# A change to a kernel

A Trainium2 kernel in raw Bass for eight cores. Each change is traced through the code before it is run; then its result is given, and at the end why.

## The inputs

The reference program's inputs, by name, type and shape, before any split over the cores:

~~~text
L0_attn_x: float32 [8, 256, 128]
L0_attn_Wq: float32 [16, 64, 128]
L0_attn_Wk: float32 [16, 64, 128]
L0_attn_Wv: float32 [16, 64, 128]
L0_attn_Wo: float32 [128, 1024]
L0_attn_bo: float32 [128]
L0_ffn_Wqkv: float32 [6, 128, 3072]
L0_ffn_q_scale: float32 [6, 64]
L0_ffn_k_scale: float32 [6, 64]
L0_ffn_Wo: float32 [6, 1024, 128]
L0_ffn_ln_g: float32 [6, 128]
L0_ffn_ln_b: float32 [6, 128]
L0_ffn_W1: float32 [6, 128, 682]
L0_ffn_b1: float32 [6, 682]
L0_ffn_W2: float32 [6, 341, 128]
L0_ffn_b2: float32 [6, 128]
L0_c: float32 [8, 128]
L0_wmod: float32 [128, 768]
L1_attn_Wq: float32 [128, 1024]
L1_attn_Wk: float32 [128, 1024]
L1_attn_Wv: float32 [128, 1024]
L1_attn_Wo: float32 [1024, 128]
L1_ffn_w_gate: float32 [352, 128]
L1_ffn_w_up: float32 [352, 128]
L1_ffn_w_down: float32 [128, 352]
L1_c: float32 [8, 128]
L1_wmod: float32 [128, 768]
~~~

## The kernel

This version passes the check below. Parts that the changes do not touch are left out, as marked.

~~~python
from contextlib import ExitStack
import numpy as np
import concourse.bass as bass
from concourse import mybir
ALU = mybir.AluOpType
ACT = mybir.ActivationFunctionType
AX = mybir.AxisListType
F32 = mybir.dt.float32
BF16 = mybir.dt.bfloat16
P = 128
NCORES = 8
S = 256
DH = 64
PAIRS = 8
INNER = PAIRS * P
# ... lines 16 to 22 left out
FIRST = 8
SC0 = float(np.float32(1.0) / np.float32(0.04))
FILL = 1.0e9
# ... lines 26 to 30 left out
HALF = S // 2
# ... lines 32 to 38 left out
        self.e, self.sem, self.base, self.n = e, sem, base, 0
# ... lines 40 to 43 left out
def build(nc, xT, cT, wmod, bo, w0, w1, wl, f1, f2, cols, tabs, mask, mats, wgu, wd, out):
    ctx = ExitStack()
    with ctx:
        def sb(name, shape, dt=F32):
# ... lines 48 to 50 left out
        X = sb("X", [P, S])
        R = sb("R", [P, S])
        H = sb("H", [P, S])
        WB = sb("WB", [P, 4 * INNER])
# ... lines 55 to 57 left out
        XS = sb("XS", [P, 2, 1 + S])
# ... lines 59 to 69 left out
        MOD = sb("MOD", [P, 2, 6])
        MT = sb("MT", [P, 2, 2])
        BO = sb("BO", [P, 1])
        KC = sb("KC", [P, 4])
        xc = sb("xc", [P, S])
        xq = sb("xq", [P, S])
# ... lines 76 to 87 left out
        qkT = sb("qkT", [P, PAIRS, 2, S])
        vb = sb("vb", [P, PAIRS, 2, P])
        mx = sb("mx", [P, 2, 16])
        bm = sb("bm", [P, 2, 16])
        LIM = sb("LIM", [P, 16])
        sm = sb("sm", [P, 2, 16])
        rq = sb("rq", [P, 4, 4])
        nb = sb("nb", [P, 2, 4])
        rs = sb("rs", [P, 2, 16])
# ... lines 97 to 105 left out
        s1 = share(0, 2, 1024)
        pe_ = share(2048, 2, 1024)
        pn = share(4096, 2, 1024)
        pt = lv_[:, :, :, :].rearrange("p l j d -> p (l j d)")[:, 0:8 * S].rearrange(
            "p (a h k n) -> p a h k n", a=2, h=2, k=2)
        ot = sb("ot", [P, 2, S])
# ... lines 112 to 124 left out
        PS = ctx.enter_context(nc.psum_tensor("PS", [P, 8, 512], F32))
# ... lines 126 to 138 left out
        s_cs = sem("s_cs")
# ... lines 140 to 184 left out
        g_qev = sem("g_qev")
        g_vev = sem("g_vev")
        g_sc = sem("g_sc")
        g_d = sem("g_d")
        g_mx = sem("g_mx")
        g_exp = sem("g_exp")
        g_w = sem("g_w")
        g_f = sem("g_f")
        g_dl = sem("g_dl")
        g_cp = sem("g_cp")
# ... lines 195 to 197 left out
        g_ptv = sem("g_ptv")
        g_av = sem("g_av")
        g_oev = sem("g_oev")
        g_wo = sem("g_wo")
        g_res = sem("g_res")
        l_res = sem("l_res")
        n_cen = sem("n_cen")
        n_sq = sem("n_sq")
        n_var = sem("n_var")
        n_ln = sem("n_ln")
        n_rs = sem("n_rs")
        n_xn = sem("n_xn")
        n_h = sem("n_h")
# ... lines 211 to 229 left out
        q_res = sem("q_res")
        COUNTERS = [g_av, g_d, g_exp, g_mx, g_oev, g_pn, g_pta, g_ptv, g_qev, g_qk, g_res, g_sc, g_tp,
# ... lines 232 to 237 stand in the diff
            for _ in range(times):
# ... lines 239 to 268 stand in the diff
            for j in range(2):
                chain(e.tensor_copy(MSKB[:, j, :].rearrange("p (u k) -> p u k", u=4),
                                    MSK[:, 1:2, 0:DH].broadcast_to([P, 4, DH])))
# ... lines 272 to 289 left out
        def rows_pe(e):
            e.wait_ge(n_diag, 1)
            for i in range(2):
                x = e.matmul(PS[:, 7, i * P:(i + 1) * P], MEAN, diag[:, i, :], start=True, stop=True)
            x.then_inc(n_row, 1)
        def rows_act(e):
# ... lines 296 to 322 stand in the diff
                i = e.matmul(PS[:, bank, j:j + 1], WM[:, k, j * P:(j + 1) * P], CE[:, k:k + 1],
                             start=True, stop=True)
            i.then_inc(s_m, 1)
        def mod_dve(e, chain, k, bank, a, b):
            chain(e.tensor_copy(MOD[:, k, a:b], PS[:, bank, a:b]))
            for j in range(a, b):
                g = MOD[:, k, j:j + 1]
                sg, ab = MT[:, 0:1, j // 3], MT[:, 1:2, j // 3]
                if j % 3 == 1:
                    chain(e.tensor_scalar(g, g, 1.0, None, ALU.add))
                if j % 3 == 2:
                    e.tensor_scalar(sg, g, 0.0, 2.0, ALU.is_ge, ALU.mult)
                    chain(e.scalar_tensor_tensor(out=ab, in0=g, scalar=-1.0, in1=g, op0=ALU.mult, op1=ALU.max))
# ... lines 336 to 342 stand in the diff
        WEIGHTS_STEPS = (0, 0, 0, 0, 2, 2, 2, 2, 5, 5, 4, 0, 0, 0, 0, 6)
        WEIGHTS_ABS, WEIGHTS_SIGN = (1, 7), (5, 13)
# ... lines 345 to 353 stand in the diff
        def place(n):
            l, r = divmod(n, 2 * QUADS)
            return l, r // QUADS, r % QUADS
        def rounds(order, after=()):
# ... lines 358 to 364 left out
        B_V, B_ITEM, B_WO, B_FFN = 3, (4, 5), 6, 7
        B_VALUES = B_V - 1, B_V
        def local_pe(e):
            before = dict(values=0, project_v=0, hidden=0)
            def project(n):
                l, j, g = place(n)
# ... lines 371 to 378 stand in the diff
                    e.wait_ge(s_t1, n - 1)
                x = XS[:, l % 2, j * HALF:(j + 1) * HALF]
# ... lines 381 to 385 left out
            def project_v(n):
                l, j, g = place(n)
                if g % 2 == 0:
# ... lines 389 to 391 left out
                    if before["hidden"]:
                        e.wait_ge(f_gu, 3 * before["hidden"])
                    if before["values"]:
                        e.wait_ge(s_oev, before["values"])
# ... lines 396 to 416 left out
            def scores(n):
# ... lines 418 to 431 left out
            def values(n):
                l, j, g = place(n)
                p = n % 2
                e.wait_ge(s_pt, n + 1)
                e.wait_ge(s_vev, n // 2 + 1)
                if n:
                    e.wait_ge(s_oev, n)
                e.wait_ge(s_vev, before["project_v"])
                if before["hidden"]:
                    e.wait_ge(f_gu, 3 * before["hidden"])
                before["values"] += 1
                blocks_ = [(j, b, b * DH + WIN, DH if b < 3 else WIN, b * WIN) for b in range(4)]
                if j:
                    blocks_.append((0, 3, 0, WIN, 0))
                for s, (k, b, a, w, o) in enumerate(blocks_):
                    d = b * 4 * DH + g * DH
                    for c, r, q in HEADS:
                        i = e.matmul(PS[r, B_VALUES[c], o:o + w], lv_[q, l % 2, k, d:d + DH], lpt[q, p, a:a + w],
                                     start=(s == 0), stop=(s == len(blocks_) - 1), skip_group_check=True)
                i.then_inc(s_av, 1)
            def project_out(n):
# ... lines 453 to 458 stand in the diff
                    w = 3 * INNER + (2 * g + c) * P
                    i = e.matmul(PS[:, B_WO, 0:HALF], WL[:, l % 2, w:w + P], ot[:, p, c * HALF:(c + 1) * HALF],
# ... lines 461 to 469 left out
            def variance(f):
                e.wait_ge(f_sq, f + 1)
                e.matmul(PS[:, B_FFN, HALF:2 * HALF], MEAN, c2[:, :], start=True, stop=True).then_inc(f_var, 1)
# ... lines 473 to 481 left out
            def hidden(f):
                l = f // 2
                e.wait_ge(s_vev, before["project_v"])
                if before["values"]:
                    e.wait_ge(s_oev, before["values"])
# ... lines 487 to 497 left out
                m.then_inc(f_y, 1)
# ... lines 499 to 511 stand in the diff
                if t % 2 == 0:
                    e.wait_ge(s_wb[t // 2], 32)
                c = HALVES[0]
# ... lines 515 to 517 left out
                e.matmul(PS[:, B_EARLY[t % 2], 2 * HALF:3 * HALF], H[:, c],
                         WB[:, 2 * INNER + t * P:2 * INNER + (t + 1) * P], start=True, stop=True).then_inc(s_early, 1)
# ... lines 520 to 527 left out
        def local_act(e):
            def squares(n):
# ... lines 530 to 533 left out
                e.activation(sq[:, p, :], PS[:, p, :], ACT.Square).then_inc(s_sq, 1)
            def evac_v(n):
                l, j, g = place(n)
                if g % 2 == 0:
# ... lines 538 to 541 left out
                    e.activation(v[:, :, g // 2 * P:(g // 2 + 1) * P],
                                 PS[:, B_V, :].rearrange("p (b m) -> p b m", b=4), ACT.Copy).then_inc(s_vev, 1)
# ... lines 544 to 570 left out
            def evac(n):
# ... lines 572 to 576 left out
                e.activation(ot[:, p, :].rearrange("p (c n) -> p c n", c=2), PS[:, a:b + 1, 0:HALF],
                             ACT.Copy).then_inc(s_oev, 1)
            def spread(f):
                e.wait_ge(f_cen, f + 1)
                e.activation(c2[:, :], PS[:, B_FFN, 0:HALF], ACT.Square).then_inc(f_sq, 1)
            def deviation(f):
                e.wait_ge(f_var, f + 1)
                e.activation(rstd[:, :], PS[:, B_FFN, HALF:2 * HALF], ACT.Ln, bias=KC[:, 2:3]).then_inc(f_ln, 1)
# ... lines 585 to 588 left out
            def gates(f):
# ... lines 590 to 593 left out
                for i, (o, w) in enumerate(FCH):
                    b = l * NV + C_B1G + i
                    e.activation(ga[0:w, i, :], PS[0:w, B_FFN, i * HALF:(i + 1) * HALF], ACT.Gelu,
# ... lines 597 to 605 stand in the diff
                             PS[:, B_EARLY[t % 2], 0:2 * HALF].rearrange("p (i n) -> p i n", i=2), ACT.Copy)
                e.activation(vb[:, t, 0, :], PS[:, B_EARLY[t % 2], 2 * HALF:3 * HALF], ACT.Copy).then_inc(s_eev, 1)
# ... lines 608 to 620 left out
        def local_dve(e):
# ... lines 622 to 627 left out
            def rotary(n):
# ... lines 629 to 634 left out
                e.tensor_tensor(t1[:, p, :].rearrange("p (i c n) -> p i c n", i=2, c=2),
                                PS[:, p, :].rearrange("p (i c n) -> p i c n", i=2, c=2), table,
                                ALU.mult).then_inc(s_t1, 1)
# ... lines 638 to 649 left out
            def maxima(n):
                p = n % 2
                e.wait_ge(s_sc, n + 1)
                top = PS[:, B_ITEM[n % 2], 4 * DH:4 * DH + 4]
# ... lines 654 to 664 left out
            def turn(n):
# ... lines 666 to 679 left out
            def normed(f):
# ... lines 681 to 683 left out
                e.scalar_tensor_tensor(out=scaled, in0=PS[:, B_FFN, 0:HALF],
                                       scalar=CO[:, l * NV + C_G:l * NV + C_G + 1], in1=rstd[:, :],
                                       op0=ALU.mult, op1=ALU.mult).then_inc(f_n, 1)
                e.wait_ge(f_n, f + 1)
                e.tensor_scalar(hl[:, :], scaled, CO[:, l * NV + C_B:l * NV + C_B + 1], None,
                                ALU.add).then_inc(f_h, 1)
            def gated(f):
                l = f // 2
                e.wait_ge(f_a, f + 1)
                for i, (o, w) in enumerate(FCH):
# ... lines 694 to 697 left out
                    e.scalar_tensor_tensor(out=hg[0:w, i, :], in0=PS[0:w, B_V, i * HALF:(i + 1) * HALF],
                                           scalar=CO[0:w, b:b + 1], in1=ga[0:w, i, :],
                                           op0=ALU.add, op1=ALU.mult).then_inc(f_gu, 1)
# ... lines 701 to 710 left out
            def join(n):
                e.wait_ge(f_out, 2 * DEPTH - 1 + n)
                c = HALVES[n]
# ... lines 714 to 720 stand in the diff
                    e.wait_ge(s_sc, ITEMS)
# ... lines 722 to 731 left out
        def rotary_table(e, l, i):
# ... lines 733 to 735 left out
            e.tensor_scalar(LT[:, l % 2, i, :], TAB[:, i, :], CO[:, c:c + 1], None, ALU.mult).then_inc(s_lt, 1)
        def local_pool(e):
# ... lines 738 to 740 left out
            def rotated(n):
# ... lines 742 to 748 left out
                e.tensor_tensor(x, x, table, ALU.mult).then_inc(s_t2, 1)
            def add(n):
# ... lines 751 to 755 left out
                e.tensor_tensor(qk[:, p, :], t1[:, p, :], rt[:, p, :], ALU.add).then_inc(s_add, 1)
            def divide(n):
# ... lines 758 to 761 left out
                e.tensor_tensor(pn[:, p, 0:256].rearrange("p (g k) -> p g k", g=4),
                                pe_[:, p, 0:256].rearrange("p (g k) -> p g k", g=4),
                                rs[:, p, 0:4].unsqueeze(2).broadcast_to([P, 4, DH]), ALU.mult).then_inc(s_pn, 1)
# ... lines 765 to 771 left out
        def score_bank(k, n, j):
            return 1 + (2 * n + j) % 3 if k else 2 + j
        def new_values(k):
            return PS[:, 0, S:S + P] if k else PS[:, 1, 0:S]
# ... lines 776 to 783 stand in the diff
                    e.wait_ge(s_wb[t // 2], (k + 1) * 16)
                e.wait_ge(g_qev, FIRST + n)
# ... lines 786 to 788 left out
                e.matmul(PS[:, 0, c], WB[:, t * P:(t + 1) * P], H[:, c], start=True, stop=True)
# ... lines 790 to 797 stand in the diff
                if k:
                    e.wait_ge(g_qev, FIRST + n)
                for j in range(k, 2):
                    i = e.matmul(new_values(k)[:, (j - k) * P:(j - k + 1) * P], H[:, j * P:(j + 1) * P],
                                 WB[:, 2 * INNER + t * P:2 * INNER + (t + 1) * P],
# ... lines 803 to 819 stand in the diff
                e.wait_ge(g_pn, FIRST + n + 1)
                e.wait_ge(g_pta, FIRST + n)
# ... lines 822 to 866 stand in the diff
                else:
                    e.activation(qkT[:, t, 0, :], PS[:, 0, 0:S], ACT.Copy, scale=1.0 / FILL)
                    e.activation(qkT[:, t, 1, :], PS[:, 0, S:2 * S], ACT.Copy).then_inc(g_qev, 1)
# ... lines 870 to 879 stand in the diff
                             ACT.Copy).then_inc(g_vev, 1)
            def exps(t, n):
                p = t % 2
                e.wait_ge(g_d if k else g_mx, FIRST + (2 * n + 2 if k else n + 1))
# ... lines 884 to 897 stand in the diff
            def evac_pt(t, n):
# ... lines 899 to 914 stand in the diff
                    e.activation(MOD[:, 1, :], PS[:, 0, 0:6], ACT.Copy).then_inc(s_m, 1)
                if s in WEIGHTS_ABS:
                    quant_act(e, WEIGHTS_ABS.index(s))
# ... lines 918 to 948 stand in the diff
                    e.wait_ge(g_mx, FIRST + n + 1)
# ... lines 950 to 956 stand in the diff
            def weights(t, n):
                p = t % 2
# ... lines 959 to 965 stand in the diff
                                      AX.X, ALU.add))
                chain(e.tensor_tensor_scan(ls[:, p, :], al[:, p, :], sm[:, p, :], 0.0, ALU.mult, ALU.add))
                e.reciprocal(wt[:, p, :], ls[:, p, :]).then_inc(g_w, 1)
                assert chain.n == WGHT[k], chain.n
            def evac_pt(t, n):
                p = t % 2
                if k and t < PAIRS - BY_VECTOR:
# ... lines 973 to 980 stand in the diff
                    e.wait_ge(g_f, FIRST + n - before + 1)
                    e.wait_ge(g_tp, FIRST + n - 1)
                    e.tensor_tensor(pn[:, p, :].rearrange("p (g q) -> p g q", g=16),
# ... lines 984 to 1008 stand in the diff
                    chain(e.tensor_tensor(u[:, :, 0:3], w[:, :, 0:3], a[:, :, 1:4], ALU.mult))
                    for i in (2, 1, 0):
                        j = e.tensor_tensor(w[:, :, i:i + 1], u[:, :, i:i + 1], w[:, :, i + 1:i + 2], ALU.mult)
# ... lines 1012 to 1014 left out
                    e.wait_ge(g_f, FIRST + n - before + 1)
# ... lines 1016 to 1019 left out
                e.tensor_tensor(v[0], v[1], f, ALU.mult).then_inc(g_pn, 1)
            def steps_down(t, n):
                p = t % 2
                e.wait_ge(g_mx, FIRST + n + 1)
                m = mx[:, p, :].rearrange("p (g k) -> p g k", k=4)
                e.tensor_tensor(dl[:, p, :].rearrange("p (g k) -> p g k", k=4)[:, :, 1:4],
                                m[:, :, 0:3], m[:, :, 1:4], ALU.subtract).then_inc(g_dl, 1)
            def besides(s):
# ... lines 1028 to 1031 left out
                    masks_pool(e)
                if s in WEIGHTS_SIGN:
# ... lines 1034 to 1040 stand in the diff
                return WG[:, n, :, :].rearrange("p k n -> p (k n)")
            return (WD, tok[:, 0:P], tok[:, P:S], hid[:, 0, :], hid[:, 1, :])[n - 3][:, :]
# ... lines 1043 to 1055 left out
        def quant_pool(e, n):
# ... lines 1057 to 1060 left out
            e.tensor_tensor(x, x, half, ALU.mult).then_inc(q_sp, 1)
        def quant(e, n, k):
# ... lines 1063 to 1065 left out
            done, before = q_op[p], n // 2 * (OPS - 2)
            if k == 0:
                e.wait_ge(q_abs, n + 1)
                e.tensor_reduce(scale, blocks(mag, n), AX.X, ALU.max).then_inc(done, 1)
            if k == 1:
                e.wait_ge(done, before + 1)
                e.tensor_scalar(scale, scale, 1.0 / 6.0, 1e-12, ALU.mult, ALU.max).then_inc(done, 1)
            if k == 2:
                e.wait_ge(done, before + 2)
                e.tensor_scalar(half, scale, 0.5, None, ALU.mult).then_inc(q_sc, 1)
            if k == 3:
                e.reciprocal(inverse, scale).then_inc(done, 1)
            if k == 4:
                e.wait_ge(done, before + 3)
# ... lines 1080 to 1093 left out
            if k == 13:
                e.wait_ge(done, before + 12)
                e.wait_ge(q_sp, n + 1)
                e.tensor_tensor(job(n), c, sgn[:, p, 0:w], ALU.mult).then_inc(q_q, 1)
        def fp4_pe(e):
# ... lines 1099 to 1107 left out
            for j, c in enumerate(HALVES):
                e.wait_ge(q_q, TOKENS + j + 1)
                e.transpose(PS[:, 7, c], tok[:, c], IDN).then_inc(q_t, 1)
# ... lines 1111 to 1119 left out
            for j in range(2):
# ... lines 1121 to 1128 left out
                for i, (o, w) in enumerate(QCH):
                    x = e.matmul(PS[:, 6 + j, 0:P], WDT[0:w, i, :], h3[0:w, i, j * P:(j + 1) * P],
                                 start=(i == 0), stop=(i == 2))
# ... lines 1132 to 1138 stand in the diff
            e.preload_act_table_set("silu_and_others")
            e.wait_ge(q_t, 1)
            e.activation(WGT[:, :, :], PS[:, 4:6, 0:QI], ACT.Copy).then_inc(q_wt, 1)
# ... lines 1142 to 1144 left out
            e.activation(WDT[0:w, 2, :], PS[0:w, 6, 2 * P:3 * P], ACT.Copy).then_inc(q_wt, 1)
            for j, c in enumerate(HALVES):
                e.wait_ge(q_t, 3 + j)
                e.activation(hT[:, c], PS[:, 7, c], ACT.Copy).then_inc(q_wt, 1)
# ... lines 1149 to 1154 left out
            for j in range(2):
# ... lines 1156 to 1158 left out
                e.activation(h3[0:w, 2, j * P:(j + 1) * P], PS[0:w, j, 2 * P:3 * P], ACT.Copy).then_inc(q_ev, 1)
# ... lines 1160 to 1162 left out
        def fp4_dve(e):
            def multiply(j):
                e.wait_ge(q_gu, 2 * j + 2)
                e.wait_ge(q_silu, j + 1)
                e.tensor_tensor(hid[:, j, :], PS[:, 4 + j, 0:QI], act_[:, j, :], ALU.mult).then_inc(q_mul, 1)
# ... lines 1168 to 1179 left out
            for j, c in enumerate(HALVES):
                e.wait_ge(q_y, j + 1)
                e.scalar_tensor_tensor(out=X[:, c], in0=PS[:, 6 + j, 0:P], scalar=MOD[:, 1, 5:6], in1=X[:, c],
                                       op0=ALU.mult, op1=ALU.add).then_inc(q_res, 1)
        block = ctx.enter_context(nc.Block())
        @block.sync
        def _(e):
            e.dma_start(X[:, :], xT).then_inc(s_x, 16)
# ... lines 1188 to 1212 left out
            e.dma_start(MSK[:, :], mask).then_inc(s_co, 16)
            e.dma_start(WM[:, 1, :], wmod[1]).then_inc(s_wm[1], 16)
# ... lines 1215 to 1221 stand in the diff
                e.wait_ge(s_wo, (l - 1) * 2 * QUADS)
                layer_weights(l)
                e.wait_ge(f_y, (l - 1) * 2)
                ffn_weights(l)
            for j, c in enumerate(HALVES):
                e.wait_ge(q_res, j + 1)
                e.dma_start(out[:, c], X[:, c]).then_inc(s_out, 16)
            e.wait_ge(s_out, 32)
        @block.tensor
        def _(e):
# ... lines 1232 to 1238 left out
            e.wait_ge(s_m, 1)
            mod_pe(e, 0, (0, 1), 2)
# ... lines 1241 to 1256 stand in the diff
            tokens_pe(e)
            fp4_pe(e)
        @block.scalar
        def _(e):
            e.preload_act_table_set("natural_log_exp_and_others")
            e.wait_ge(s_ct, 16)
            e.activation(CE[:, :], CT[:, :], ACT.Exp, scale=-1.0).then_inc(s_c, 1)
            e.wait_ge(s_kc, 1)
# ... lines 1265 to 1275 stand in the diff
            fp4_act(e)
# ... lines 1277 to 1293 left out
        def _(e):
# ... lines 1295 to 1302 left out
            e.tensor_tensor(CE[:, :], CT[:, :], CR[:, :], ALU.mult).then_inc(s_m, 1)
# ... lines 1304 to 1308 left out
            e.wait_ge(s_bo, 16)
# ... lines 1310 to 1319 stand in the diff
def _tables():
    half = np.arange(0, DH, 2, dtype=np.float32)
    inv = (np.float32(1.0) / np.float32(10000.0) ** (half / np.float32(DH))).astype(np.float32)
    tok = np.arange(S, dtype=np.float32)
    freq = np.concatenate([tok[:, None] * inv[None, :]] * 2, -1)
    base = ((half + np.float32(0.4 * DH)) / np.float32(1.4 * DH)).astype(np.float32)
# ... lines 1326 to 1384 left out
~~~

## The check

Each version is built for the chip and then run in the instruction-level simulator with its race detector on. The run must end, and the outputs must be finite and agree with the reference within bounds. A version can fail by a data race, a semaphore race, a deadlock, NaN or inf, wrong values, a read of memory that it has not written, or a refusal by the build. The simulator fills memory that was never written with NaN and refuses most reads of bytes that still belong to an earlier tile. The race detector takes semaphore waits and drains, with what follows from them, as order. Queue order serves between TensorE's matmuls and transposes, except in the row-tile case below; on another engine it does not order a compute instruction's write after an earlier compute instruction's read, whatever the distance. It also counts as data races, when nothing orders them, two engines on one PSUM bank and 32-partition quadrant, reads included; two matmuls from different row tiles of one tiling mode into one bank and quadrant; and two Pool instructions in which different Q7 cores both read or both write the same 16 partitions, the cores being counted from each operand's start partition. A wait on an engine's compute instruction covers its earlier compute instructions. Most reads of SBUF or PSUM bytes last written under another tensor's name are refused, padding included.

## Change 1, to the kernel above

~~~diff
--- before.py
+++ after.py
@@ -232,6 +232,9 @@
                     g_vev, g_vp, g_w, g_wo, g_f]
         MEAN, CENTRE, ONES, IDN, HEADS2 = (MAT[:, i, :] for i in range(5))
         B_LN = 1
+        FOR_LAYERS, FOR_BLOCK = (1, 2), (3, 4)
+        def ln_bank(call):
+            return 6 if call in FOR_LAYERS else B_LN
         B_EARLY = 0, 4
         HALVES = slice(0, HALF), slice(HALF, S)
         def keep_warm(e, bank, times):
@@ -239,30 +242,32 @@
                 e.matmul(PS[:, bank, 0:P], idle[:, :], idle[:, :], start=True, stop=True)
         def ln_centre(e, call, ready, count, c=slice(0, S)):
             e.wait_ge(ready, count)
-            e.matmul(PS[:, B_LN, c], CENTRE, X[:, c], start=True, stop=True).then_inc(n_cen, 1)
+            e.matmul(PS[:, ln_bank(call), c], CENTRE, X[:, c], start=True, stop=True).then_inc(n_cen, 1)
         def ln_variance(e, call, c=slice(0, S)):
             e.wait_ge(n_sq, call + 1)
-            e.matmul(PS[:, B_LN, S + c.start:S + c.stop], MEAN, xq[:, c], start=True, stop=True).then_inc(n_var, 1)
+            e.matmul(PS[:, ln_bank(call), S + c.start:S + c.stop], MEAN, xq[:, c],
+                     start=True, stop=True).then_inc(n_var, 1)
         def ln_square(e, call, c=slice(0, S)):
             e.wait_ge(n_cen, call + 1)
-            e.activation(xq[:, c], PS[:, B_LN, c], ACT.Square).then_inc(n_sq, 1)
+            e.activation(xq[:, c], PS[:, ln_bank(call), c], ACT.Square).then_inc(n_sq, 1)
         def ln_deviation(e, call, c=slice(0, S)):
             e.wait_ge(n_var, call + 1)
-            e.activation(xq[:, c], PS[:, B_LN, S + c.start:S + c.stop], ACT.Ln, bias=KC[:, 2:3]).then_inc(n_ln, 1)
+            e.activation(xq[:, c], PS[:, ln_bank(call), S + c.start:S + c.stop], ACT.Ln,
+                         bias=KC[:, 2:3]).then_inc(n_ln, 1)
             e.wait_ge(n_ln, call + 1)
             e.activation(xq[:, c], xq[:, c], ACT.Exp, scale=-0.5).then_inc(n_rs, 1)
         def ln_apply(e, call, k, scale, offset, c=slice(0, S)):
             g, o = MOD[:, k, scale:scale + 1], MOD[:, k, offset:offset + 1]
             e.wait_ge(n_rs, call + 1)
-            e.scalar_tensor_tensor(out=xc[:, c], in0=PS[:, B_LN, c], scalar=g, in1=xq[:, c],
+            e.scalar_tensor_tensor(out=xc[:, c], in0=PS[:, ln_bank(call), c], scalar=g, in1=xq[:, c],
                                    op0=ALU.mult, op1=ALU.mult).then_inc(n_xn, 1)
             e.wait_ge(n_xn, call + 1)
-            if call != 1:
+            if call not in FOR_LAYERS:
                 e.tensor_scalar(H[:, c], xc[:, c], o, None, ALU.add).then_inc(n_h, 1)
             else:
                 for h in range(2):
                     r = slice(h * DH, (h + 1) * DH)
-                    i = e.tensor_scalar(XS[r, 0, h:h + S], xc[r, :], o[r, :], None, ALU.add)
+                    i = e.tensor_scalar(XS[r, 0, c.start + h:c.stop + h], xc[r, c], o[r, :], None, ALU.add)
                 i.then_inc(n_h, 1)
         def masks_pool(e):
             chain = Chain(e, s_band, 0)
@@ -296,27 +301,27 @@
             e.wait_ge(n_row, 1)
             e.activation(rows[:, :, :], PS[:, 7, 0:2 * P].rearrange("p (i n) -> p i n", i=2), ACT.Copy)
         def tokens_pe(e):
-            e.wait_ge(g_res, FIRST + 2)
+            e.wait_ge(g_res, FIRST + 3)
             for c in HALVES:
                 i = e.matmul(PS[:, B_LN, c], X[:, c], CENTRE, start=True, stop=True)
             i.then_inc(n_cen, 1)
         def tokens_act(e):
-            e.wait_ge(n_cen, 5)
+            e.wait_ge(n_cen, 6)
             for j, c in enumerate(HALVES):
                 i = e.activation(xq[:, c], PS[:, B_LN, c], ACT.Square, accum_out=dev[:, j:j + 1])
             i.then_inc(n_sq, 1)
-            e.wait_ge(n_sq, 5)
+            e.wait_ge(n_sq, 6)
             e.activation(dev[:, :], dev[:, :], ACT.Ln, bias=KC[:, 2:3], scale=1.0 / P).then_inc(n_ln, 1)
-            e.wait_ge(n_ln, 5)
+            e.wait_ge(n_ln, 6)
             e.activation(dev[:, :], dev[:, :], ACT.Exp, scale=-0.5).then_inc(n_rs, 1)
         def tokens_dve(e):
-            e.wait_ge(n_rs, 5)
+            e.wait_ge(n_rs, 6)
             for j, c in enumerate(HALVES):
                 i = e.scalar_tensor_tensor(out=xc[:, c], in0=PS[:, B_LN, c], scalar=dev[:, j:j + 1], in1=rows[:, 0, :],
                                            op0=ALU.mult, op1=ALU.mult)
                 i.then_inc(n_xn, 1)
             for j, c in enumerate(HALVES):
-                e.wait_ge(n_xn, 5 + j)
+                e.wait_ge(n_xn, 6 + j)
                 e.tensor_tensor(tok[:, c], xc[:, c], rows[:, 1, :], ALU.add).then_inc(n_h, 1)
         def mod_pe(e, k, columns, bank):
             for j in columns:
@@ -336,7 +341,15 @@
                     e.tensor_scalar(sg, sg, -1.0, None, ALU.add)
                     chain(e.tensor_scalar(ab, ab, 0.25, None, ALU.max))
                     chain(e.tensor_tensor(g, sg, ab, ALU.mult))
-        NS, LAST = PAIRS, 12
+        NS, LAST = (PAIRS + 1, PAIRS), 12
+        def pair(t):
+            return min(t, PAIRS - 1)
+        def queries(k, t):
+            return HALVES[t - PAIRS + 1] if k == 0 and t >= PAIRS - 1 else slice(0, S)
+        def by_query(k, t, x):
+            x = x.rearrange("p (h j n) -> p h j n", h=2, j=2)
+            c = queries(k, t)
+            return x[:, :, c.start // HALF:c.stop // HALF, :]
         HEADS = [(i // 2, slice(i % 2 * DH, (i % 2 + 1) * DH), slice(i * WIN, (i + 1) * WIN)) for i in range(4)]
         BY_VECTOR = 2
         OPS, BEHIND = 14, 8
@@ -345,9 +358,10 @@
         TABLES, MASKS, MODULATION = (1, 2, 3, 4), 6, 10
         ZEROED = 7
         def steps(e, base, stages, beside=None):
-            for s in range(NS + LAST):
+            items = NS[1 if base else 0]
+            for s in range(items + LAST):
                 for stage, lag in stages:
-                    if 0 <= s - lag < NS:
+                    if 0 <= s - lag < items:
                         stage(s - lag, base + s - lag)
                 if beside is not None:
                     beside(s)
@@ -371,8 +385,8 @@
                 if g == 0:
                     if j == 0:
                         e.wait_ge(s_wl[l % 2], 16 * (l // 2 + 1))
-                    if n == 0:
-                        e.wait_ge(n_h, 2)
+                    if l == 0:
+                        e.wait_ge(n_h, 2 + j)
                     if l:
                         e.wait_ge(f_out, 2 * (l - 1) + j + 1)
                 if n >= 2:
@@ -453,6 +467,8 @@
                 l, j, g = place(n)
                 p = n % 2
                 e.wait_ge(s_oev, n + 1)
+                if n == 0:
+                    e.wait_ge(n_h, 3)
                 if g == 0 and n:
                     e.wait_ge(f_mid, n // QUADS)
                 for c in range(2):
@@ -499,13 +515,13 @@
             def half_centre(n):
                 e.wait_ge(s_t1, ITEMS)
                 keep_warm(e, 0, 20)
-                ln_centre(e, 2, l_res, 1, HALVES[0])
+                ln_centre(e, FOR_BLOCK[0], l_res, 1, HALVES[0])
             def half_variance(n):
                 keep_warm(e, 0, 18)
-                ln_variance(e, 2, HALVES[0])
+                ln_variance(e, FOR_BLOCK[0], HALVES[0])
             def early(t):
                 if t == 0:
-                    e.wait_ge(n_h, 3)
+                    e.wait_ge(n_h, 4)
                     e.wait_ge(s_exp, ITEMS)
                 if t >= 2:
                     e.wait_ge(s_eev, t - 1)
@@ -597,9 +613,9 @@
                                  bias=CO[0:w, b:b + 1]).then_inc(f_ge, 1)
                 e.preload_act_table_set("natural_log_exp_and_others")
             def half_square(n):
-                ln_square(e, 2, HALVES[0])
+                ln_square(e, FOR_BLOCK[0], HALVES[0])
             def half_deviation(n):
-                ln_deviation(e, 2, HALVES[0])
+                ln_deviation(e, FOR_BLOCK[0], HALVES[0])
             def evac_early(t):
                 e.wait_ge(s_early, t + 1)
                 e.activation(qkT[:, t, :, 0:HALF],
@@ -714,7 +730,7 @@
                 e.scalar_tensor_tensor(out=X[:, c], in0=R[:, c], scalar=MOD[:, 0, 5:6], in1=X[:, c],
                                        op0=ALU.mult, op1=ALU.add).then_inc(l_res, 1)
             def half_apply(n):
-                ln_apply(e, 2, 1, 1, 0, HALVES[0])
+                ln_apply(e, FOR_BLOCK[0], 1, 1, 0, HALVES[0])
             def quantize(n):
                 if n == 0:
                     e.wait_ge(s_ssq, ITEMS)
@@ -776,8 +792,11 @@
         def block_pe(e, k):
             new = slice(k * HALF, S)
             def project(t, n):
+                if t == PAIRS:
+                    return
+                n = k * PAIRS + t
                 if t == 0:
-                    e.wait_ge(n_h, 3 * k + 1)
+                    e.wait_ge(n_h, 4 * k + 1)
                     if k:
                         e.wait_ge(s_eev, PAIRS)
                 if t % 2 == 0:
@@ -790,8 +809,11 @@
                 e.matmul(PS[:, 0, S + c.start:2 * S], WB[:, INNER + t * P:INNER + (t + 1) * P], H[:, c],
                          start=True, stop=True).then_inc(g_qk, 1)
             def project_v(t, n):
+                if t == PAIRS:
+                    return
+                n = k * PAIRS + t
                 if t == 0:
-                    e.wait_ge(n_h, 3 * k + 1)
+                    e.wait_ge(n_h, 4 * k + 1)
                 if t % 2 == 0:
                     e.wait_ge(s_wb[t // 2], (k + 1) * 16)
                 e.wait_ge(g_vev, FIRST + n)
@@ -803,17 +825,18 @@
                                  start=True, stop=True)
                 i.then_inc(g_vp, 1)
             def scores(t, n):
-                p = t % 2
+                if t == PAIRS:
+                    return
                 if n == 0:
                     e.wait_ge(s_pz, ZEROED)
-                e.wait_ge(g_qev, FIRST + n + 1)
+                e.wait_ge(g_qev, FIRST + k * PAIRS + t + 1)
                 e.wait_ge(g_d, FIRST + 2 * n - k)
                 for j in range(2):
                     for h in range(2):
                         r = slice(h * DH, (h + 1) * DH)
-                        i = e.matmul(PS[:, score_bank(k, n, h), j * S:(j + 1) * S], qkT[r, t, 0, j * P:(j + 1) * P],
+                        i = e.matmul(PS[:, score_bank(k, t, h), j * S:(j + 1) * S], qkT[r, t, 0, j * P:(j + 1) * P],
                                      qkT[r, t, 1, :], start=True, stop=True)
-                        if j:
+                        if j or queries(k, t).stop == HALF:
                             i.then_inc(g_sc, 1)
             def turn(t, n):
                 p = t % 2
@@ -822,45 +845,49 @@
                 e.wait_ge(g_ptv, FIRST + n)
                 for h in range(2):
                     for kt in range(2):
-                        for j in range(2):
-                            o = kt * S + j * P
-                            c = (2 * h + j) * S + kt * P
-                            i = e.transpose(PS[:, 4 + h, o:o + P], pn[:, p, c:c + P], IDN)
+                        for a in range(queries(k, t).start, queries(k, t).stop, P):
+                            c = (2 * h + a // P) * S + kt * P
+                            i = e.transpose(PS[:, 4 + h, kt * S + a:kt * S + a + P], pn[:, p, c:c + P], IDN)
                 i.then_inc(g_tp, 1)
             def values(t, n):
                 p = t % 2
                 e.wait_ge(g_pta, FIRST + n + 1)
                 e.wait_ge(g_ptv, FIRST + n + 1)
                 e.wait_ge(g_oev, FIRST + n)
+                c = queries(k, t)
                 for h in range(2):
                     for kt in range(2):
-                        i = e.matmul(PS[h * DH:(h + 1) * DH, 6, 0:S],
-                                     vb[:, t, kt, h * DH:(h + 1) * DH], pt[:, p, h, kt, :],
+                        i = e.matmul(PS[h * DH:(h + 1) * DH, 6, c],
+                                     vb[:, pair(t), kt, h * DH:(h + 1) * DH], pt[:, p, h, kt, c],
                                      start=(kt == 0), stop=(kt == 1), skip_group_check=True)
                 i.then_inc(g_av, 1)
             def project_out(t, n):
                 p = t % 2
                 e.wait_ge(g_oev, FIRST + n + 1)
                 if t == 0:
-                    e.wait_ge(g_res, FIRST + k)
-                i = e.matmul(PS[:, 7, 0:S], WB[:, 3 * INNER + t * P:3 * INNER + (t + 1) * P],
-                             ot[:, p, :], start=(t == 0), stop=(t == NS - 1))
+                    e.wait_ge(g_res, FIRST + 2 * k)
+                c = queries(k, t)
+                i = e.matmul(PS[:, 7, c], WB[:, 3 * INNER + pair(t) * P:3 * INNER + (pair(t) + 1) * P],
+                             ot[:, p, c], start=(t == 0), stop=(t >= PAIRS - 1))
                 i.then_inc(g_wo, 1)
             def fill(s):
                 if k == 0 and s == 8:
                     e.wait_ge(s_wm[1], 16)
-                    e.wait_ge(g_qev, FIRST + NS)
+                    e.wait_ge(g_qev, FIRST + PAIRS)
                     mod_pe(e, 1, range(6), 0)
-            order = ([(scores, 1), (project, 0), (project_v, 0), (project_out, 6), (values, 4), (turn, 3)],
-                     [(scores, 1), (project_v, 0), (project, 0), (project_out, 7), (values, 5), (turn, 4)])[k]
-            steps(e, k * NS, order, fill)
+            order = ([(scores, 1), (project, 0), (project_v, 0), (project_out, 5), (turn, 3), (values, 4)],
+                     [(scores, 1), (project_v, 0), (project, 0), (project_out, 6), (turn, 4), (values, 5)])[k]
+            steps(e, k * NS[0], order, fill)
         def block_act(e, k):
             new = slice(k * HALF, S)
             def evac_qk(t, n):
+                if t == PAIRS:
+                    return
+                n = k * PAIRS + t
                 e.wait_ge(g_qk, FIRST + n + 1)
                 if k:
                     e.wait_ge(g_vp, FIRST + n + 1)
-                    e.wait_ge(g_sc, FIRST + 2 * (n - PAIRS + 1))
+                    e.wait_ge(g_sc, FIRST + 2 * (t + 1))
                 if k:
                     e.activation(qkT[:, t, :, new], PS[:, 0, :].rearrange("p (i n) -> p i n", i=2)[:, :, new],
                                  ACT.Copy).then_inc(g_qev, 1)
@@ -870,10 +897,17 @@
             def copy_scores(t, n):
                 e.wait_ge(g_sc, FIRST + 2 * n + 1)
                 e.wait_ge(g_exp, FIRST + n - 1)
-                e.activation(s1[:, t % 2, 0:2 * S], PS[:, 2, :], ACT.Copy).then_inc(g_cp, 1)
+                c = queries(k, t)
+                e.activation(s1[:, t % 2, 0:2 * S].rearrange("p (j n) -> p j n", j=2)[:, c.start // HALF:c.stop // HALF, :],
+                             PS[:, 2, :].rearrange("p (j n) -> p j n", j=2)[:, c.start // HALF:c.stop // HALF, :],
+                             ACT.Copy).then_inc(g_cp, 1)
             def evac_v(t, n):
+                if t == PAIRS:
+                    return
+                n = k * PAIRS + t
                 e.wait_ge(g_vp, FIRST + n + 1)
-                e.wait_ge(g_av, FIRST + n - 7)
+                if k:
+                    e.wait_ge(g_av, FIRST + (t + 1 if t < PAIRS - 1 else NS[0]))
                 if k:
                     e.wait_ge(g_qk, FIRST + n + 1)
                 e.activation(vb[:, t, k:, :], new_values(k).rearrange("p (j d) -> p j d", d=P),
@@ -884,14 +918,15 @@
                 e.wait_ge(g_pn, FIRST + n - 1)
                 e.wait_ge(g_w, FIRST + n - 1)
                 if k == 0:
-                    for g in range(4):
+                    c = queries(k, t)
+                    for g in [2 * h + j for h in range(2) for j in range(c.start // HALF, c.stop // HALF)]:
                         i = e.activation(pe_[:, p, g * S:(g + 1) * S], s1[:, p, g * S:(g + 1) * S],
                                          ACT.Exp, bias=nb[:, p, g:g + 1], scale=-SC0 * FILL,
                                          accum_out=sm[:, p, g:g + 1])
                     i.then_inc(g_exp, 1)
                 else:
                     a, d = (v[:, p, :].rearrange("p (g k) -> p g k", k=4)[:, :, 1:4] for v in (al, dl))
-                    e.wait_ge(g_dl, n - PAIRS + 1)
+                    e.wait_ge(g_dl, t + 1)
                     e.activation(a, d, ACT.Exp, scale=DH ** -0.5)
                     e.activation(pe_[:, p, :], s1[:, p, :], ACT.Exp,
                                  scale=DH ** -0.5).then_inc(g_exp, 1)
@@ -899,16 +934,18 @@
                 p = t % 2
                 e.wait_ge(g_tp, FIRST + n + 1)
                 e.wait_ge(g_av, FIRST + n - 1)
-                e.activation(pt[:, p, 0, :, :].rearrange("p a n -> p (a n)"), PS[:, 4, :],
+                c = queries(k, t)
+                e.activation(pt[:, p, 0, :, c], PS[:, 4, :].rearrange("p (a n) -> p a n", a=2)[:, :, c],
                              ACT.Copy).then_inc(g_pta, 1)
                 if k and t < PAIRS - BY_VECTOR:
-                    e.activation(pt[:, p, 1, :, :].rearrange("p a n -> p (a n)"), PS[:, 5, :],
+                    e.activation(pt[:, p, 1, :, c], PS[:, 5, :].rearrange("p (a n) -> p a n", a=2)[:, :, c],
                                  ACT.Copy).then_inc(g_ptv, 1)
             def evac_o(t, n):
                 p = t % 2
                 e.wait_ge(g_av, FIRST + n + 1)
                 e.wait_ge(g_wo, FIRST + n - 1)
-                e.activation(ot[:, p, :], PS[:, 6, 0:S], ACT.Copy).then_inc(g_oev, 1)
+                c = queries(k, t)
+                e.activation(ot[:, p, c], PS[:, 6, c], ACT.Copy).then_inc(g_oev, 1)
             def besides(s):
                 if s == MODULATION:
                     e.wait_ge(s_m, 4)
@@ -918,31 +955,33 @@
                     quant_sign(e, WEIGHTS_ABS.index(s))
             order = ([(evac_v, 1), (copy_scores, 1), (evac_pt, 4), (evac_qk, 0), (exps, 2), (evac_o, 4)],
                      [(evac_qk, 0), (evac_v, 0), (evac_o, 5), (evac_pt, 4), (exps, 1)])[k]
-            steps(e, k * NS, order, besides if k == 0 else None)
+            steps(e, k * NS[0], order, besides if k == 0 else None)
         def block_dve(e, k):
             SOFT, WGHT = (2, 1), (0, 2)
-            before = k * NS
+            before = k * NS[0]
             def soft(t, n):
                 p = t % 2
                 chain = Chain(e, s_cs, before * SOFT[0] + (n - before) * SOFT[k])
                 e.wait_ge(g_exp, FIRST + n - 1)
                 if k == 0:
-                    s1v = s1[:, p, :].rearrange("p (j n) -> p j n", j=2)
+                    x, bank = (by_query(k, t, v) for v in (s1[:, p, :], PS[:, 2:4, :].rearrange("p h n -> p (h n)")))
+                    top = by_query(k, t, PS[:, 6, S + 4 * p:S + 4 * p + 4])
                     e.wait_ge(g_sc, FIRST + 2 * n + 2)
-                    chain(e.tensor_scalar(s1v[:, 1, :], PS[:, 3, :], 0.0, None, ALU.is_equal))
+                    chain(e.tensor_scalar(x[:, 1], bank[:, 1], 0.0, None, ALU.is_equal))
                     e.wait_ge(g_cp, n + 1)
-                    e.scalar_tensor_tensor(out=s1v[:, 0, :], in0=PS[:, 2, :], scalar=0.0, in1=s1v[:, 0, :],
+                    e.scalar_tensor_tensor(out=x[:, 0], in0=bank[:, 0], scalar=0.0, in1=x[:, 0],
                                            op0=ALU.is_equal, op1=ALU.subtract).then_inc(g_d, 1)
-                    e.tensor_tensor(s1v[:, 1, :], s1v[:, 1, :], PS[:, 3, :], ALU.subtract).then_inc(g_d, 1)
+                    e.tensor_tensor(x[:, 1], x[:, 1], bank[:, 1], ALU.subtract).then_inc(g_d, 1)
+                    if t:
+                        weights(t - 1, n - 1)
                     e.wait_ge(g_d, FIRST + 2 * n + 2)
-                    chain(e.tensor_reduce(mx[:, p, 0:4], s1[:, p, :].rearrange("p (g q) -> p g q", g=4),
-                                          AX.X, ALU.min))
-                    e.tensor_scalar(nb[:, p, :], mx[:, p, 0:4], SC0 * FILL, None, ALU.mult).then_inc(g_mx, 1)
+                    chain(e.tensor_reduce(top, x, AX.X, ALU.min))
+                    e.tensor_scalar(by_query(k, t, nb[:, p, :]), top, SC0 * FILL, None, ALU.mult).then_inc(g_mx, 1)
                 else:
                     for j in range(2):
                         e.wait_ge(g_sc, FIRST + 2 * n + j + 1)
                         i = e.tensor_reduce(bm[:, p, 8 * j:8 * j + 8],
-                                            PS[:, score_bank(k, n, j), :].rearrange("p (g q) -> p g q", g=8),
+                                            PS[:, score_bank(k, t, j), :].rearrange("p (g q) -> p g q", g=8),
                                             AX.X, ALU.max)
                     chain(i)
                     e.tensor_tensor_scan(mx[:, p, :], LIM[:, :], bm[:, p, :], 0.0, ALU.min, ALU.max).then_inc(g_mx, 1)
@@ -950,7 +989,7 @@
                     for j in range(2):
                         e.tensor_tensor(
                             s1[:, p, j * 512:(j + 1) * 512].rearrange("p (g q) -> p g q", g=8),
-                            PS[:, score_bank(k, n, j), :].rearrange("p (g q) -> p g q", g=8),
+                            PS[:, score_bank(k, t, j), :].rearrange("p (g q) -> p g q", g=8),
                             mx[:, p, 8 * j:8 * j + 8].rearrange("p (g o) -> p g o", o=1)
                             .broadcast_to([P, 8, 64]), ALU.subtract).then_inc(g_d, 1)
                 assert chain.n == SOFT[k]
@@ -959,7 +998,7 @@
                 e.wait_ge(g_exp, FIRST + n + 1)
                 e.wait_ge(g_pn, FIRST + n - 1)
                 if k == 0:
-                    e.reciprocal(rs[:, p, 0:4], sm[:, p, 0:4]).then_inc(g_w, 1)
+                    e.reciprocal(by_query(k, t, rs[:, p, 0:4]), by_query(k, t, sm[:, p, 0:4])).then_inc(g_w, 1)
                     return
                 chain = Chain(e, s_cw, (n - before) * WGHT[k])
                 chain(e.tensor_reduce(sm[:, p, :], pe_[:, p, :].rearrange("p (g q) -> p g q", g=16),
@@ -973,8 +1012,9 @@
                     return
                 e.wait_ge(g_tp, FIRST + n + 1)
                 e.wait_ge(g_av, FIRST + n - 1)
-                e.tensor_copy(pt[:, p, 1, :, :].rearrange("p a n -> p (a n)"),
-                              PS[:, 5, :]).then_inc(g_ptv, 1)
+                c = queries(k, t)
+                e.tensor_copy(pt[:, p, 1, :, c],
+                              PS[:, 5, :].rearrange("p (a n) -> p a n", a=2)[:, :, c]).then_inc(g_ptv, 1)
             def divide(t, n):
                 if t >= PAIRS - BY_VECTOR:
                     p = t % 2
@@ -984,25 +1024,30 @@
                                     pe_[:, p, :].rearrange("p (g q) -> p g q", g=16),
                                     wt[:, p, :].unsqueeze(2).broadcast_to([P, 16, 64]), ALU.mult).then_inc(g_pn, 1)
             def residual(t, n):
-                if t == NS - 1:
+                if t >= PAIRS - 1:
+                    c = queries(k, t)
                     e.wait_ge(g_wo, FIRST + n + 1)
-                    e.scalar_tensor_tensor(out=X[:, :], in0=PS[:, 7, 0:S], scalar=MOD[:, k, 2:3], in1=X[:, :],
+                    e.scalar_tensor_tensor(out=X[:, c], in0=PS[:, 7, c], scalar=MOD[:, k, 2:3], in1=X[:, c],
                                            op0=ALU.mult, op1=ALU.add).then_inc(g_res, 1)
             def quantize(s):
                 for o in range(sum(WEIGHTS_STEPS[:s]), sum(WEIGHTS_STEPS[:s + 1])):
                     quant(e, o // OPS, o % OPS)
-            order = ([(residual, 7), (evac_pt, 3), (soft, 0), (weights, 1)],
+            def last_weights(t, n):
+                if t == NS[0] - 1:
+                    weights(t, n)
+            order = ([(residual, 6), (evac_pt, 3), (soft, 0), (last_weights, 1)],
                      [(divide, 3), (residual, 5), (soft, 0), (evac_pt, 4), (weights, 1)])[k]
-            steps(e, k * NS, order, quantize if k == 0 else None)
+            steps(e, k * NS[0], order, quantize if k == 0 else None)
         def block_pool(e, k):
-            before = k * NS
+            before = k * NS[0]
             def divide(t, n):
                 p = t % 2
                 e.wait_ge(g_w, FIRST + n + 1)
                 e.wait_ge(g_tp, FIRST + n - 1)
                 if k == 0:
-                    v = [a[:, p, :].rearrange("p (g q) -> p g q", g=4) for a in (pn, pe_)]
-                    f = rs[:, p, 0:4].rearrange("p (g o) -> p g o", o=1).broadcast_to([P, 4, S])
+                    v = [by_query(k, t, a[:, p, :]) for a in (pn, pe_)]
+                    f = by_query(k, t, rs[:, p, 0:4])
+                    f = f.broadcast_to(v[0].shape)
                 else:
                     chain = Chain(e, s_cp, (n - before) * 3)
                     w, a, u = (v[:, p, :].rearrange("p (g k) -> p g k", k=4) for v in (wt, al, rs))
@@ -1034,7 +1079,7 @@
                     quant_pool(e, WEIGHTS_SIGN.index(s))
             order = ([(divide, 0)],
                      [(steps_down, 1), (divide, 2)])[k]
-            steps(e, k * NS, order, besides if k == 0 else None)
+            steps(e, k * NS[0], order, besides if k == 0 else None)
         TOKENS, HIDDEN = 4, 6
         def job(n):
             if n < 3:
@@ -1132,7 +1177,7 @@
                 x.then_inc(q_y, 1)
         def fp4_act(e):
             for j in range(2):
-                e.wait_ge(n_h, 5 + j)
+                e.wait_ge(n_h, 6 + j)
                 quant_act(e, TOKENS + j)
             for j in range(2):
                 quant_sign(e, TOKENS + j)
@@ -1215,7 +1260,7 @@
             for l in range(2):
                 layer_weights(l)
                 ffn_weights(l)
-            e.wait_ge(g_wo, FIRST + NS)
+            e.wait_ge(g_wo, FIRST + NS[0])
             for i in range(QUADS):
                 block_weights(w1, i)
             for l in range(2, DEPTH):
@@ -1241,16 +1286,16 @@
             mod_pe(e, 0, (2, 3, 4, 5), 7)
             e.wait_ge(s_mat[1], 16)
             block_pe(e, 0)
-            keep_warm(e, 0, 12)
-            ln_centre(e, 1, g_res, FIRST + 1)
-            keep_warm(e, 0, 12)
-            ln_variance(e, 1)
-            keep_warm(e, 0, 22)
+            for j, call in enumerate(FOR_LAYERS):
+                keep_warm(e, 0, 8)
+                ln_centre(e, call, g_res, FIRST + 1 + j, HALVES[j])
+                keep_warm(e, 0, 8)
+                ln_variance(e, call, HALVES[j])
             local_pe(e)
             keep_warm(e, 5, 20)
-            ln_centre(e, 3, l_res, 2, HALVES[1])
+            ln_centre(e, FOR_BLOCK[1], l_res, 2, HALVES[1])
             keep_warm(e, 5, 8)
-            ln_variance(e, 3, HALVES[1])
+            ln_variance(e, FOR_BLOCK[1], HALVES[1])
             rows_pe(e)
             keep_warm(e, 5, 20)
             block_pe(e, 1)
@@ -1265,11 +1310,12 @@
             ln_square(e, 0)
             ln_deviation(e, 0)
             block_act(e, 0)
-            ln_square(e, 1)
-            ln_deviation(e, 1)
+            for j, call in enumerate(FOR_LAYERS):
+                ln_square(e, call, HALVES[j])
+                ln_deviation(e, call, HALVES[j])
             local_act(e)
-            ln_square(e, 3, HALVES[1])
-            ln_deviation(e, 3, HALVES[1])
+            ln_square(e, FOR_BLOCK[1], HALVES[1])
+            ln_deviation(e, FOR_BLOCK[1], HALVES[1])
             rows_act(e)
             block_act(e, 1)
             tokens_act(e)
@@ -1310,10 +1356,11 @@
             chain(e.tensor_tensor(BO[:, :], BO[:, :], MOD[:, 0, 2:3], ALU.mult))
             chain(e.tensor_scalar(X[:, :], X[:, :], BO[:, :], None, ALU.add))
             block_dve(e, 0)
-            ln_apply(e, 1, 0, 4, 3)
+            for j, call in enumerate(FOR_LAYERS):
+                ln_apply(e, call, 0, 4, 3, HALVES[j])
             local_dve(e)
             rows_dve(e)
-            ln_apply(e, 3, 1, 1, 0, HALVES[1])
+            ln_apply(e, FOR_BLOCK[1], 1, 1, 0, HALVES[1])
             block_dve(e, 1)
             tokens_dve(e)
             fp4_dve(e)
~~~

### Trace

1. Hunks, in the diff's order.
 - `ln_bank(call)`: calls 1 and 2 use bank 6, the rest bank 1. `ln_*` follow it, and `ln_apply` writes XS by half.
 - `tokens_*`: waits on g_res, n_cen, n_sq, n_ln, n_rs and n_xn rise by one.
 - `NS = (9, 8)`, with helpers `pair`, `queries`, `by_query`; `steps` takes its item count by block.
 - `local_pe`: n_h waits `2 + j`, and n_h 3 in `project_out`. The early half waits n_h 4.
 - `block_pe`: item 8 skips project, project_v and scores. `scores` may increment g_sc on j=0. turn, values (bank 6) and project_out (bank 7) go by half; turn now precedes values, and project_out has lag 5.
 - `block_act`: copy, exps, evac_pt and evac_o by half; evac_v gets a new g_av wait.
 - `block_dve`: `top` lies in PSUM bank 6, columns S+4p to S+4p+3. weights(t-1) moves inside soft. residual goes by half.
 - `block_pool`: divide by half.
 - fp4 n_h 6+j; sync waits g_wo FIRST+9; main streams run calls 1 to 4.

2. Norm counts. The n_h increments are call 0: 1, calls 1 and 2: 2 and 3, calls 3 and 4: 4 and 5, tokens: 6 and 7. `early` waits 4, block 1 waits 4*1+1 = 5, fp4 waits 6+j. All agree. g_res goes 8 to 10 after block 0 and to 11 after block 1; `tokens_pe` waits 8+3 = 11. This closes.

3. Items and `queries`. For k=0, t=0..6 give slice(0,256), t=7 gives slice(0,128), t=8 gives slice(128,256). Block 1 base is 9 and runs n=9..16. For t=8, project, project_v and scores return. g_qev and g_vev count k*8+t, so block 1 starts at FIRST+8. The indices agree.

4. g_sc. Items 0..6 give 2 each: 14. Item 7 has `queries(k, t).stop == HALF`, so all four matmuls increment: 18 in total. soft(8) waits FIRST+18, and block 1 item 0 (n=9) waits FIRST+19. The counts match, so no deadlock arises here.

5. Can the early increments of item 7 expose a bank? The order is j=0,h=0 in bank 2 (g_sc 8+15), j=0,h=1 in bank 3 (8+16), j=1,h=0 in bank 2 (8+17), j=1,h=1 in bank 3 (8+18). copy_scores(7) waits `g_sc, FIRST + 2 * n + 1` = 8+15, then ScalarE reads columns 0:256 of bank 2. PE issues the third matmul into columns 256:512 of bank 2, and no wait stands between the matmuls. Both touch all four quadrants of the bank. The Trainium skill (PSUM page) states that two engines on one bank and quadrant collide even at disjoint columns. Nothing orders ScalarE's read and PE's third write: a race. soft(7), released at 8+16, reads banks 3 and 2 in the same way against the third and fourth matmuls.

6. Bank 6 and `top`. The old code reduced into `mx[:, p, 0:4]` in SBUF. Now `chain(e.tensor_reduce(top, x, AX.X, ALU.min))` writes bank 6 from VectorE, and the next `tensor_scalar` reads it there. PE writes bank 6 in `values`, and ScalarE reads it in `evac_o`. Are they kept apart?
 - Take soft(3), DVE step 3. Its waits are g_exp FIRST+2, g_sc FIRST+8, g_cp 4, its g_d, and weights(2) waiting g_exp FIRST+3 and g_pn FIRST+1.
 - PE step 4 issues scores(3), project(4), project_v(4), turn(1), values(0). The g_sc wait covers PE up to scores(3); values(0) comes after it.
 - values(0) waits g_pta FIRST+1, g_ptv FIRST+1 and g_oev FIRST+0. g_ptv comes from DVE evac_pt(0), which DVE step 3 issues before soft(3). g_pta comes from ACT step 4.
 - turn(1), before values(0), needs pn(1), hence weights(1), which sits inside soft(2). scores(3) needs g_d of item 2 and g_qev of item 3. The projections need g_qev and g_vev of items up to 3.
 - No wait of values(0) reaches the `top` write of soft(3).
 - In the other direction, soft(3) needs exps(2) through weights(2). ACT step 4 issues evac_pt(0), evac_qk(4), exps(2), evac_o(0). evac_qk(4) follows project_v(4)'s predecessors, yet exps(2) precedes evac_o(0), so no g_av reaches soft(3).
 The VectorE write and read and the PE write share bank 6 on every quadrant with no order. evac_o(0) on ScalarE is unordered against the same VectorE pair. The question is answered by a race, repeated for middle items such as soft(5) against values(2).

7. Bank 7 by halves. residual(7) waits g_wo FIRST+8 and reads bank 7 columns 0:128 at DVE step 13. project_out(8) waits g_oev FIRST+9 and writes columns 128:256 at PE step 13. Its chain back to DVE ends at evac_pt(8), DVE step 11, which precedes residual(7). residual(7) does not wait for g_wo FIRST+9. This is another unordered pair on one bank. Values themselves stay right: start is set only at t=0 over both halves, and each half gets eight pairs.

8. Deadlock check over the new order. soft(t) calls weights(t-1), which needs exps(t-1) at ACT step t+1. Ahead of that stand evac_v(t), copy_scores(t), whose scores(t) need g_d of t-1 and g_qev of t, evac_pt(t-3), whose turn(t-3) is at PE step t, and evac_qk(t+1), whose project needs g_qev of t. exps(t-1) needs g_mx of t-1, set in soft(t-1). For t=3 these are ACT step 4, turn(0), project(4) and g_mx 8+3, all reachable. Item 8 gets weights by `last_weights` at step 9. No cycle appears.

9. Operands. `by_query` on four elements gives [P,2,2,1]. `top` and nb are fp32, and VectorE may write fp32 to PSUM. Pool's divide reads pe_ and rs and writes pn, all in SBUF. sm is written for exactly the groups that `by_query` reads, and unselected groups of s1 and pe_ are not read. Among these operands no refusal by the build or unwritten read shows.

10. evac_v for block 1 waits g_av FIRST+t+1 for t<7 and FIRST+9 for t=7, which covers both halves that read vb of pair 7. Closed. Block 1's evac_qk has `FIRST + 2 * (t + 1)`, which covers block 0's reads of qkT: for t=7 it is 8+16, covering j=0 queries for both heads. The j=1 matmuls of item 7 are covered by evac_qk's own wait on g_qk, which a later PE matmul of block 1 increments.

11. Weighing. Steps 5, 6 and 7 give unordered accesses by two engines to one PSUM bank and quadrant. Step 6 comes first in the run and holds by wait structure, whatever the timing. The numbers and counters otherwise balance, so neither a hang nor wrong values should precede it. The forecast is a data race on bank 6, between the VectorE `top` write and PE's `values`.

Verdict before the run: it fails with a data race (chance of passing: 4 in 100).

### Result

The version failed with a data race.

~~~text
PsumBankConflict: PSUM bank conflict (core 0): DVE WRITE(PS) and the earlier PE WRITE(PS) both use PSUM bank 6, partitions 0-31, and nothing orders them: the earlier instruction is PE instruction #94 and engine DVE is only synchronized with PE instructions through #82.
Prior Instruction I-268 :  PE Matmult out=[dt.float32@PS_set+3072:[[4096, 64], [1, 256]]] in=[dt.float32@lv_set+256:[[4096, 128], [1, 256]], dt.float32@vb_set+128:[[2048, 128], [1, 64]]] start_tensor_calc=False stop_tensor_calc=True tile_size=(128, 64) tile_position=(0, 0) 
Current Instruction I-7595 : DVE TensorReduce wait:S[g_d]>=16 out=[dt.float32@PS_set+3332:[[4096, 128], [1, 4]]] in=[dt.float32@SH_set+1024:[[6144, 128], [256, 4], [1, 256]]] op=AluOpType.min axis=AxisListType.X  update:S[s_cs]++1
~~~

## Why change 1 failed

Another version passed the same check. Against the failing version (the hunks that bear on the fault; 5 others are left out):

~~~diff
--- before.py
+++ after.py
@@ -836,8 +840,8 @@
                         r = slice(h * DH, (h + 1) * DH)
                         i = e.matmul(PS[:, score_bank(k, t, h), j * S:(j + 1) * S], qkT[r, t, 0, j * P:(j + 1) * P],
                                      qkT[r, t, 1, :], start=True, stop=True)
-                        if j or queries(k, t).stop == HALF:
-                            i.then_inc(g_sc, 1)
+                        if j:
+                            i.then_inc(g_sc, 2 if k == 0 and t == PAIRS - 1 else 1)
             def turn(t, n):
                 p = t % 2
                 e.wait_ge(g_pn, FIRST + n + 1)
@@ -866,9 +870,11 @@
                 e.wait_ge(g_oev, FIRST + n + 1)
                 if t == 0:
                     e.wait_ge(g_res, FIRST + 2 * k)
+                if t == PAIRS:
+                    e.wait_ge(g_res, FIRST + 1)
                 c = queries(k, t)
                 i = e.matmul(PS[:, 7, c], WB[:, 3 * INNER + pair(t) * P:3 * INNER + (pair(t) + 1) * P],
-                             ot[:, p, c], start=(t == 0), stop=(t >= PAIRS - 1))
+                             ot[:, p, c], start=(t == 0), stop=(t == NS[k] - 1), skip_group_check=True)
                 i.then_inc(g_wo, 1)
             def fill(s):
                 if k == 0 and s == 8:
@@ -965,15 +973,13 @@
                 e.wait_ge(g_exp, FIRST + n - 1)
                 if k == 0:
                     x, bank = (by_query(k, t, v) for v in (s1[:, p, :], PS[:, 2:4, :].rearrange("p h n -> p (h n)")))
-                    top = by_query(k, t, PS[:, 6, S + 4 * p:S + 4 * p + 4])
-                    e.wait_ge(g_sc, FIRST + 2 * n + 2)
+                    top = by_query(k, t, mx[:, p, 0:4])
+                    e.wait_ge(g_sc, FIRST + 2 * scored(t) + 2)
                     chain(e.tensor_scalar(x[:, 1], bank[:, 1], 0.0, None, ALU.is_equal))
                     e.wait_ge(g_cp, n + 1)
                     e.scalar_tensor_tensor(out=x[:, 0], in0=bank[:, 0], scalar=0.0, in1=x[:, 0],
                                            op0=ALU.is_equal, op1=ALU.subtract).then_inc(g_d, 1)
                     e.tensor_tensor(x[:, 1], x[:, 1], bank[:, 1], ALU.subtract).then_inc(g_d, 1)
-                    if t:
-                        weights(t - 1, n - 1)
                     e.wait_ge(g_d, FIRST + 2 * n + 2)
                     chain(e.tensor_reduce(top, x, AX.X, ALU.min))
                     e.tensor_scalar(by_query(k, t, nb[:, p, :]), top, SC0 * FILL, None, ALU.mult).then_inc(g_mx, 1)
~~~

In block 0, `top = by_query(k, t, PS[:, 6, S + 4 * p:S + 4 * p + 4])` moves the minima from `mx` in SBUF into bank 6, which `values` writes.

The reported TensorReduce waits for g_d>=16 = 8+2*3+2, so it is soft(3). Its output 3332 = 3072+256+4 is bank 6, p=1. The matmul reads `vb_set+128` with start False, so it is values(0), h=0, kt=1.

The latest PE work that soft(3) waits for comes through scores(3) and, via `weights(2)`, exps(2) and the earlier evac_qk(4), through project(4). After project(4), PE issues two project_v(4) matmuls, eight transposes of turn(1) and two values(0) matmuls. That is twelve instructions, matching #82 to #94. In the other direction, the last VectorE instruction that values(0) waits for is evac_pt(0), issued before soft(3).

The columns are disjoint, but the bank and quadrant are shared. The check's rule, also in the Trainium skill's PSUM page, forbids two engines there without order. `top = by_query(k, t, mx[:, p, 0:4])` takes VectorE off bank 6 within block 0, which cures this conflict. By that page a chip raises `PSUM_COLLISION`, with wrong reads or dropped writes, whenever the accesses coincide. Not run.

The trace in hindsight. The forecast was right. Step 6 decided it and named the reported pair, soft(3) against values(0). Its vague "evac_qk(4) follows project_v(4)'s predecessors" misses that this path orders VectorE after project(4), the #82 of the message.

Step 9 is false for items 7 and 8: "`by_query` on four elements gives [P,2,2,1]", where the half items give [P,2,1,1].

Steps 5 and 7 named further bank races, which the message does not settle. The passing version has neither. Item 7 now increments g_sc only at j=1, by 2, soft waits for `FIRST + 2 * scored(t) + 2` (the definition of `scored` is not printed), and the final half's project_out waits for `g_res, FIRST + 1`.

To carry over. When a small result moves from SBUF into spare columns of a PSUM bank, check order in both directions against every other engine's use of that bank and quadrant; disjoint columns do not help.
